# A change to a kernel

A Trainium2 kernel in Tile for eight cores. Each change is traced through the code before it is run; then its result is given, and at the end why.

## The inputs

From the reference program:

~~~python
kernel_name = 'mk_sandwich_d1_jaxref_r8_d74506'
~~~

The reference program's inputs, by name, type and shape, before any split over the cores:

~~~text
L0_attn_x: bfloat16 [16, 256, 128]
L0_attn_w_qkv: bfloat16 [384, 128]
L0_attn_b_qkv: bfloat16 [384]
L0_attn_w_o: bfloat16 [128, 128]
L0_attn_b_o: bfloat16 [128]
L0_ffn_Wqkv: bfloat16 [384, 128]
L0_ffn_bqkv: bfloat16 [384]
L0_ffn_Wo: bfloat16 [128, 128]
L0_ffn_bo: bfloat16 [128]
L0_ffn_g1: bfloat16 [128]
L0_ffn_be1: bfloat16 [128]
L0_ffn_g2: bfloat16 [128]
L0_ffn_be2: bfloat16 [128]
L0_ffn_Wg: bfloat16 [8, 128]
L0_ffn_W1: bfloat16 [8, 128, 512]
L0_ffn_b1: bfloat16 [8, 512]
L0_ffn_W2: bfloat16 [8, 512, 128]
L0_ffn_b2: bfloat16 [8, 128]
~~~

## The kernel

This version passes the check below.

~~~python
from contextlib import ExitStack
import ml_dtypes
import numpy as np
import concourse.bass as bass
import concourse.tile as tile
from concourse import mybir
from concourse.kernels.custom_comms.mesh import tile_mesh_allgather_device, tile_mesh_alltoall_device
F32 = mybir.dt.float32
BF16 = mybir.dt.bfloat16
F16 = mybir.dt.float16
ALU = mybir.AluOpType
AF = mybir.ActivationFunctionType
AX = mybir.AxisListType
EPS = 1e-5
GROUPS = [list(range(8))]
LN_EXP_SET = 6
CAP = 64
def input_shard_spec():
    return {"L0_attn_x": (("core_a", "core_b", "hbm"), None, None)}
def _consts():
    p = np.arange(128)
    eye = np.eye(128)
    pos = p % 8
    bf = np.zeros((128, 7, 128), np.float32)
    bf[:, 0] = eye
    bf[:, 1] = eye - 1.0 / 128
    bf[:, 2] = p[:, None] < p[None, :]
    bf[:, 3] = 1.0
    for r in range(8):
        bf[r, 4] = pos == r
        bf[r, 5] = -30000.0 * (pos != r)
    blk = np.zeros((128, 8, 64), np.float32)
    for r in range(8):
        blk[r, r] = 1.0
    for e in range(2):
        bf[e, 6, 64 * e : 64 * e + 64] = 1.0
    base = np.zeros((128, 2, 8), np.float32)
    base[0] = float(CAP) * np.arange(8)
    bf = np.concatenate([bf.reshape(128, -1), blk.reshape(128, -1), base.reshape(128, -1)], 1)
    f32 = np.zeros((128, 128 + 4 + 4 + 16 + 16), np.float32)
    f32[:, 0:128] = eye - 1.0 / 128
    for k in range(4):
        f32[:, 128 + k] = (p % 32) // 8 == k
        f32[:, 132 + k] = p + 128 * k
    f32[:, 136:152] = np.tile(float(CAP) * np.arange(8), 2)[None, :]
    f32[:, 152:168] = np.tile(8.0 - np.arange(8), 2)[None, :]
    h = np.zeros((128, 512 + 256), np.float16)
    h[:, :512] = np.arange(512)[None, :]
    h[:, 512:640] = eye
    h[:, 640:768] = 1.0
    return bf.astype(ml_dtypes.bfloat16), f32, h
def kernel(tc: tile.TileContext, ins: dict, outs: list) -> None:
    nc = tc.nc
    out = outs[0]
    x = ins["L0_attn_x"]
    cb_np, cf_np, ch_np = _consts()
    cb_d = nc.inline_tensor(cb_np, name="cb")
    cf_d = nc.inline_tensor(cf_np, name="cf")
    ch_d = nc.inline_tensor(ch_np, name="ch")
    V, A, G, T = nc.vector, nc.scalar, nc.gpsimd, nc.tensor
    with (
        tc.tile_pool(name="const", bufs=1) as cp,
        tc.tile_pool(name="work", bufs=1) as wk,
        tc.tile_pool(name="rot", bufs=3) as rot,
        tc.tile_pool(name="psa", bufs=2, space=bass.MemoryType.PSUM) as psa,
        tc.tile_pool(name="psp", bufs=1, space=bass.MemoryType.PSUM) as psp,
        ExitStack() as st1,
    ):
        A.add_instruction(
            mybir.InstLoadActFuncSet(
                name=nc.get_next_instruction_name(), engine=mybir.EngineType.Activation,
                act_func_set_id=LN_EXP_SET, ins=[], outs=[],
            )
        )
        psb = st1.enter_context(tc.tile_pool(name="psb", bufs=2, space=bass.MemoryType.PSUM))
        def acc(dt=F32, n=512):
            return psa.tile([128, n], dt, name="acc", tag="acc")
        def bank(which, dt=F32, n=512):
            return psp.tile([128, n], dt, name=which, tag=which)
        def wt(shape, dt, name):
            return wk.tile(shape, dt, name=name)
        x0 = wt([128, 4, 128], BF16, "x0")
        nc.sync.dma_start(out=x0[:].rearrange("p b d -> p (b d)"), in_=x[:, :, :].rearrange("s (n b) d -> (s n) (b d)", b=4))
        cb = cp.tile([128, cb_np.shape[1]], BF16, name="cb")
        nc.scalar.dma_start(out=cb[:, 0:256], in_=cb_d[:, 0:256])
        ident, cen, tri, ones_b, mskl, mskr = (cb[:, 128 * k : 128 * k + 128] for k in range(6))
        blk = cb[:, 896 : 896 + 512]
        base16 = cb[:, 1408:1424]
        blkT = cb[:, 768:896]
        wq1 = cp.tile([128, 3, 128], BF16, name="wq1")
        nc.scalar.dma_start(out=wq1[:], in_=ins["L0_attn_w_qkv"][:, :].rearrange("(t p) d -> p t d", p=128))
        brow = cp.tile([12, 128], BF16, name="brow")
        nc.sync.dma_start(out=brow[0:3, :], in_=ins["L0_attn_b_qkv"][:].rearrange("(t p) -> t p", p=128))
        cf = cp.tile([128, cf_np.shape[1]], F32, name="cf")
        G.dma_start(out=cf[:, 128:], in_=cf_d[:, 128:])
        wo1 = cp.tile([128, 128], BF16, name="wo1")
        nc.scalar.dma_start(out=wo1[:], in_=ins["L0_attn_w_o"][:, :])
        nc.sync.dma_start(out=brow[3:6, :], in_=ins["L0_ffn_bqkv"][:].rearrange("(t p) -> t p", p=128))
        wq2 = cp.tile([128, 3, 128], BF16, name="wq2")
        G.dma_start(out=wq2[:], in_=ins["L0_ffn_Wqkv"][:, :].rearrange("(t p) d -> p t d", p=128))
        wo2 = cp.tile([128, 128], BF16, name="wo2")
        G.dma_start(out=wo2[:], in_=ins["L0_ffn_Wo"][:, :])
        wg = cp.tile([8, 128], BF16, name="wg")
        G.dma_start(out=wg[:], in_=ins["L0_ffn_Wg"][:, :])
        G.dma_start(out=cf[:, 0:128], in_=cf_d[:, 0:128])
        for k, nm in enumerate(("L0_attn_b_o", "L0_ffn_bo", "L0_ffn_g1", "L0_ffn_be1")):
            nc.sync.dma_start(out=brow[6 + k : 7 + k, :], in_=ins[nm][:].unsqueeze(0))
        nc.sync.dma_start(out=cb[:, 256:], in_=cb_d[:, 256:])
        gb = cp.tile([128, 4, 128], BF16, name="gb")
        for k, nm in enumerate(("L0_ffn_g1", "L0_ffn_be1", "L0_ffn_g2", "L0_ffn_be2")):
            nc.sync.dma_start(out=gb[:, k, :], in_=ins[nm][:].partition_broadcast(128))
        ch = cp.tile([128, ch_np.shape[1]], F16, name="ch")
        nc.sync.dma_start(out=ch[:], in_=ch_d[:, :])
        iota, ident16, ones16 = ch[:, 0:512], ch[:, 512:640], ch[:, 640:768]
        b1p = cp.tile([128, 4, 128], BF16, name="b1p")
        G.memset(b1p[:], 0.0)
        nc.sync.dma_start(out=b1p[0:8, :, :], in_=ins["L0_ffn_b1"][:, :].rearrange("(k e) (c f) -> (e c) k f", e=2, c=4))
        b2p = cp.tile([128, 4, 128], BF16, name="b2p")
        G.memset(b2p[:], 0.0)
        nc.sync.dma_start(out=b2p[0:2, :, :], in_=ins["L0_ffn_b2"][:, :].rearrange("(k e) d -> e k d", e=2))
        w1 = cp.tile([128, 8, 512], BF16, name="w1")
        nc.sync.dma_start(out=w1[:], in_=ins["L0_ffn_W1"][:, :, :].rearrange("e d f -> d e f"))
        w2 = cp.tile([128, 32, 128], BF16, name="w2")
        nc.sync.dma_start(out=w2[:], in_=ins["L0_ffn_W2"][:, :, :].rearrange("e (c p) d -> p (e c) d", p=128))
        epsc = cp.tile([128, 1], F32, name="epsc")
        V.memset(epsc[:], EPS)
        def moments(src, n, name):
            st = wt([128, n, 6], F32, name + "_st")
            mv = wt([128, n, 2], F32, name + "_mv")
            for b in range(n):
                V.bn_stats(out=st[:, b, :], in_=src[:, b, :])
            for b in range(n):
                V.bn_aggr(out=mv[:, b, :], in_=st[:, b, :])
            return mv
        def rstd(mv, n, name):
            ln = wt([128, n], F32, name + "_ln")
            rs = wt([128, n], F32, name + "_rs")
            A.activation(out=ln[:], in_=mv[:, :, 1], func=AF.Ln, bias=epsc[:])
            A.activation(out=rs[:], in_=ln[:], func=AF.Exp, scale=-0.5)
            return rs
        def stats(src, n, name):
            mv = moments(src, n, name)
            return mv, rstd(mv, n, name)
        def norm(eng, dst, src, mv, rs, b):
            eng.tensor_scalar(
                out=dst, in0=src, scalar1=mv[:, b, 0:1], scalar2=rs[:, b : b + 1], op0=ALU.subtract, op1=ALU.mult
            )
        turn = iter(range(100))
        def crit(dt=F32, n=512):
            return bank("po%d" % (next(turn) % 2), dt, n)
        a32 = wt([128, 4, 128], F32, "a32")
        a16 = wt([128, 4, 128], BF16, "a16")
        alo = wt([128, 4, 128], BF16, "alo")
        def cpt(shape, dt, name):
            return cp.tile(shape, dt, name=name)
        bc, bcb = cpt([128, 12], F32, "bc"), cpt([128, 12], BF16, "bcb")
        wo1T, wq2T, wo2T = cpt([128, 128], BF16, "wo1T"), cpt([128, 3, 128], BF16, "wq2T"), cpt([128, 128], BF16, "wo2T")
        wgT, wgp, bo2c = cpt([128, 8], BF16, "wgT"), cpt([128, 8], F32, "wgp"), cpt([128, 1], F32, "bo2c")
        bo1p, bo2p = cpt([128, 128], BF16, "bo1p"), cpt([128, 128], BF16, "bo2p")
        gch, gcl, goh, gol = (cpt([128, 8], BF16, n) for n in ("gch", "gcl", "goh", "gol"))
        colb, lc = cpt([128, 2, 128], BF16, "colb"), cpt([128, 8], F32, "lc")
        G.memset(bo1p[:], 0.0)
        G.memset(bo2p[:], 0.0)
        def prep():
            pb = acc(BF16, 1024)
            T.transpose(pb[:, 0:12], brow[:], ident[0:12, 0:12])
            pw = acc()
            T.matmul(pw[:, 0:128], lhsT=wo1[:], rhs=cen, start=True, stop=True)
            A.copy(out=bc[:, 0:10], in_=pb[:, 0:10])
            A.copy(out=bcb[:, 0:10], in_=pb[:, 0:10])
            A.copy(out=wo1T[:], in_=pw[:, 0:128])
            yield
            pw = acc()
            T.matmul(pw[0:1, 0:128], lhsT=bcb[:, 2:3], rhs=wo1T[:], start=True, stop=False)
            T.matmul(pw[0:1, 0:128], lhsT=bcb[:, 6:7], rhs=cen, start=False, stop=True)
            A.copy(out=bo1p[0:1, :], in_=pw[0:1, 0:128])
            yield
            pt = acc(BF16, 1024)
            for t in range(3):
                T.transpose(pt[:, 128 * t : 128 * t + 128], wq2[:, t, :], ident)
            V.tensor_copy(out=wq2T[:].rearrange("p t e -> p (t e)"), in_=pt[:, 0:384])
            yield
            pb = acc(BF16, 1024)
            T.transpose(pb[:, 0:128], wo2[:], ident)
            T.transpose(pb[:, 128:136], wg[:], ident[0:8, 0:8])
            V.tensor_copy(out=wo2T[:], in_=pb[:, 0:128])
            V.tensor_copy(out=wgT[:], in_=pb[:, 128:136])
            V.tensor_scalar(out=wgp[:], in0=pb[:, 128:136], scalar1=bc[:, 8:9], scalar2=None, op0=ALU.mult)
            V.tensor_copy(out=colb[:, 1, :], in_=bc[:, 9:10].to_broadcast([128, 128]))
            yield
            pw = acc()
            T.matmul(pw[:, 0:8], lhsT=cf[:, 0:128], rhs=wgp[:], start=True, stop=True)
            V.tensor_copy(out=gch[:], in_=pw[:, 0:8])
            V.tensor_tensor(out=gcl[:], in0=pw[:, 0:8], in1=gch[:], op=ALU.subtract)
            yield
            pw = acc()
            T.matmul(pw[0:1, 0:128], lhsT=bcb[:, 5:6], rhs=wo2T[:], start=True, stop=False)
            T.matmul(pw[0:1, 0:128], lhsT=bcb[:, 7:8], rhs=ident, start=False, stop=True)
            V.tensor_copy(out=bo2p[0:1, :], in_=pw[0:1, 0:128])
            pw = acc()
            T.matmul(pw[:, 0:1], lhsT=wo2T[:], rhs=bcb[:, 5:6], start=True, stop=True)
            V.tensor_tensor(out=bo2c[:], in0=pw[:, 0:1], in1=bc[:, 7:8], op=ALU.add)
            V.tensor_copy(out=colb[:, 0, :], in_=bo2c[:].to_broadcast([128, 128]))
            yield
            pw = acc()
            T.matmul(pw[:, 0:8], lhsT=wo2[:], rhs=gch[:], start=True, stop=False)
            T.matmul(pw[:, 0:8], lhsT=wo2[:], rhs=gcl[:], start=False, stop=True)
            V.tensor_copy(out=goh[:], in_=pw[:, 0:8])
            V.tensor_tensor(out=gol[:], in0=pw[:, 0:8], in1=goh[:], op=ALU.subtract)
            pw = acc()
            T.matmul(pw[:, 0:8], lhsT=colb[:, 1, :], rhs=wgT[:], start=True, stop=True)
            V.tensor_copy(out=lc[:], in_=pw[:, 0:8])
            yield
        kT = wt([128, 512], BF16, "kT")
        qb = wt([128, 512], BF16, "qb")
        q4 = wt([128, 4, 512], BF16, "q4")
        vA = wt([128, 4, 16, 9], BF16, "vA")
        G.memset(vA[:, :, :, 8:9], 1.0)
        aT3 = wt([128, 2, 4, 64], BF16, "aT")
        aT = aT3[:].rearrange("p s b t -> p (s b t)")
        wq1T = cp.tile([128, 3, 128], BF16, name="wq1T")
        bc1 = cp.tile([128, 3], F32, name="bc1")
        pieces = prep()
        pqk = {}
        def masked_q(cs):
            for k in range(4):
                V.tensor_scalar(out=q4[:, k, cs], in0=qb[:, cs], scalar1=cf[:, 128 + k : 129 + k], scalar2=None, op0=ALU.mult)
        def qk(s, pq, pk):
            cs = slice(256 * s, 256 * s + 256)
            T.matmul(pq[:, 0:256], lhsT=wq1T[:, 0, :], rhs=aT[:, cs], start=True, stop=True)
            T.matmul(pk[:, 0:256], lhsT=wq1T[:, 1, :], rhs=aT[:, cs], start=True, stop=True)
            A.activation(out=kT[:, cs], in_=pk[:, 0:256], func=AF.Identity, bias=bc1[:, 1:2])
            V.tensor_scalar(out=qb[:, cs], in0=pq[:, 0:256], scalar1=bc1[:, 0:1], scalar2=None, op0=ALU.add)
        def values(s):
            pv = acc()
            for m in range(2):
                t = 2 * s + m
                T.matmul(pv[:, 128 * m : 128 * m + 128], lhsT=aT[:, 128 * t : 128 * t + 128], rhs=wq1T[:, 2, :], start=True, stop=True)
            V.tensor_copy(out=vA[:, 2 * s : 2 * s + 2, :, 0:8], in_=pv[:, 0:256].rearrange("p (t h c) -> p t h c", t=2, h=16))
        def setup():
            pt = crit(BF16, 1024)
            for t in range(3):
                T.transpose(pt[:, 128 * t : 128 * t + 128], wq1[:, t, :], ident)
            mv, rs = stats(x0, 4, "ln0")
            A.copy(out=wq1T[:].rearrange("p t e -> p (t e)"), in_=pt[:, 0:384])
            pb = acc(BF16, 1024)
            T.transpose(pb[:, 0:3], brow[0:3, :], ident[0:3, 0:3])
            A.copy(out=bc1[:], in_=pb[:, 0:3])
            for b in range(4):
                norm(V, a16[:, b, :], x0[:, b, :], mv, rs, b)
            pt = crit(BF16, 1024)
            for b in range(4):
                T.transpose(pt[:, 128 * b : 128 * b + 128], a16[:, b, :], ident)
            for s in range(2):
                (V.tensor_copy if s == 0 else A.copy)(
                    out=aT3[:, s], in_=pt[:, 0:512].rearrange("p (b s n) -> p s b n", b=4, s=2)[:, s],
                )
            next(pieces)
            big = [psb.tile([128, 1024], F32, name="pqk", tag="big") for _ in range(2)]
            qk(0, big[0], big[1])
            masked_q(slice(0, 128))
            qk(1, crit(), crit())
            values(0)
            scores(0)
            scores(1)
            next(pieces)
            masked_q(slice(256, 384))
            values(1)
            return mv, rs
        SC1 = float(1.0 / np.sqrt(np.float32(128)))
        SC2 = float(1.0 / np.sqrt(32.0))
        sct = {}
        steps = [(s, ip, m) for s in range(2) for ip in range(2) for m in range(2)]
        def scores(n):
            g, (s, ip, m) = n // 8, steps[n % 8]
            sc = sct[n] = psb.tile([128, 1024], F32, name="sc", tag="big")
            for i2 in range(2):
                i = 2 * ip + i2
                T.matmul(
                    sc[:, 512 * i2 : 512 * i2 + 512].rearrange("p (j l) -> p j l", j=4),
                    lhsT=kT[32 * i : 32 * i + 32, 256 * s + 128 * m : 256 * s + 128 * m + 128],
                    rhs=q4[32 * i : 32 * i + 32, :, 256 * s + 128 * g : 256 * s + 128 * g + 128],
                    start=True, stop=True, tile_position=(32 * i, 0),
                )
        hTs, pos = {}, {}
        def heads(g, s):
            po = pos.pop((g, s))
            pov = po[:, 0:144].rearrange("p (h c) -> p h c", h=16)
            rc = wt([128, 16], F32, "rc%d%d" % (g, s))
            V.reciprocal(out=rc[:], in_=pov[:, :, 8])
            hd = wt([128, 16, 8], BF16, "hd%d%d" % (g, s))
            V.tensor_tensor(out=hd[:], in0=pov[:, :, 0:8], in1=rc[:].unsqueeze(2).to_broadcast([128, 16, 8]), op=ALU.mult)
            return hd
        def turn_heads(g, s, hd):
            pt = acc(BF16, 1024)
            T.transpose(pt[:, 0:128], hd[:].rearrange("p h c -> p (h c)"), ident)
            V.tensor_copy(
                out=hTs[g][:].rearrange("p (b s n) -> p s b n", b=2, s=2)[:, s],
                in_=pt[:, 0:128].rearrange("p (b n) -> p b n", b=2),
            )
        def step(n, mid=None):
            g, (s, ip, m) = n // 8, steps[n % 8]
            if n % 8 == 0:
                hTs[g] = wt([128, 256], BF16, "hT%d" % g)
            if (ip, m) == (0, 0):
                pos[g, s] = bank("po%d" % s)
            e = rot.tile([128, 8, 128], BF16, name="ex", tag="ex")
            A.activation(out=e[:].rearrange("p j l -> p (j l)"), in_=sct.pop(n)[:], func=AF.Exp, scale=SC1)
            if n + 2 < 16:
                scores(n + 2)
            if mid:
                mid()
            pov = pos[g, s][:, 0:144].rearrange("p (h c) -> p h c", h=16)
            for ij in range(8):
                h = 8 * ip + ij
                T.matmul(
                    pov[:, h, :], lhsT=e[:, ij, :], rhs=vA[:, 2 * s + m, h, :],
                    start=(ip == 0 and m == 0 and ij == 0), stop=(m == 1), skip_group_check=True,
                )
        prs, x1ss, lns = {}, {}, {}
        def residual(g, part):
            if part == 0:
                prs[g] = acc() if g == 0 else bank("po0")
            kw = dict(start=part == 0, stop=False, skip_group_check=True)
            prv = prs[g][:, 0:256].rearrange("p (b d) -> p b d", b=2)
            bs = slice(2 * g, 2 * g + 2)
            if part == 0:
                T.matmul(prv, lhsT=ident, rhs=a16[:, bs, :], **kw)
            elif part == 1:
                T.matmul(prv, lhsT=ident, rhs=alo[:, bs, :], **kw)
            else:
                T.matmul(prv, lhsT=ones_b, rhs=bo1p[:].unsqueeze(1).to_broadcast([128, 2, 128]), **kw)
        def project(g):
            prv = prs[g][:, 0:256].rearrange("p (b d) -> p b d", b=2)
            for b in range(2):
                T.matmul(
                    prv[:, b, :], lhsT=hTs[g][:, 128 * b : 128 * b + 128], rhs=wo1T[:], start=False, stop=True, skip_group_check=True
                )
            lns[g] = moments(prv, 2, "ln1%d" % g)
        def finish1(g):
            prv = prs[g][:, 0:256].rearrange("p (b d) -> p b d", b=2)
            rs = rstd(lns[g], 2, "ln1%d" % g)
            x1s = x1ss[g] = wt([128, 2, 128], F32, "x1s%d" % g)
            for b in range(2):
                V.scalar_tensor_tensor(
                    out=x1s[:, b, :], in0=prv[:, b, :], scalar=rs[:, b : b + 1], in1=x0[:, 2 * g + b, :], op0=ALU.mult, op1=ALU.add
                )
        def exchange(g, x1s):
            x1 = wt([128, 2, 128], F32, "x1%d" % g)
            tile_mesh_alltoall_device(
                tc, x1[:].rearrange("p b d -> p (b d)"), x1s[:].rearrange("p b d -> p (b d)"),
                pattern="R (s a S) f -> S (R s a) f", sizes={"S": 8, "R": 8, "s": 2, "a": 8}, replica_groups=GROUPS,
            )
            return x1
        g1b, be1b, g2b, be2b = (gb[:, k, :] for k in range(4))
        q2s, v2s = [], []
        for g in range(2):
            q2 = wt([128, 4, 256], BF16, "q2%d" % g)
            G.memset(q2[:], 0.0)
            v2 = wt([128, 2, 4, 33], BF16, "v2%d" % g)
            G.memset(v2[:, :, :, 32:33], 1.0)
            q2s.append(q2)
            v2s.append(v2)
        x1 = [None, None]
        ET = mybir.EngineType
        with tc.manual_schedule(engines={ET.PE, ET.Activation, ET.DVE}):
            mv, rs = setup()
            for b in range(4):
                norm(G, a32[:, b, :], x0[:, b, :], mv, rs, b)
                G.tensor_tensor(out=alo[:, b, :], in0=a32[:, b, :], in1=a16[:, b, :], op=ALU.subtract)
            hd = {}
            mids = {
                4: lambda: turn_heads(0, 0, hd[0]),
                8: lambda: turn_heads(0, 1, hd[1]),
                9: lambda: project(0),
                12: lambda: turn_heads(1, 0, hd[2]),
            }
            for n in range(16):
                step(n, mids.get(n))
                if n % 4 == 3:
                    hd[n // 4] = heads(n // 8, n // 4 % 2)
                if n < 2:
                    masked_q(slice(256 * n + 128, 256 * n + 256))
                if n < 5:
                    next(pieces, None)
                if n in (5, 6, 7):
                    residual(0, n - 5)
                elif n == 11:
                    finish1(0)
                    x1[0] = exchange(0, x1ss[0])
                elif n in (13, 14, 15):
                    residual(1, n - 13)
            turn_heads(1, 1, hd[3])
            project(1)
            finish1(1)
            x1[1] = exchange(1, x1ss[1])
        st1.close()
        psc = st1.enter_context(tc.tile_pool(name="psc", bufs=4, space=bass.MemoryType.PSUM))
        def layer2(g, x1):
            N = lambda nm: "%s%d" % (nm, g)
            def bk(tag, dt=F32, n=512):
                if g == 1:
                    return psc.tile([128, n], dt, name="cc", tag="cc")
                return acc(dt, n) if tag == "acc" else bank(tag, dt, n)
            ev = V.tensor_copy if g == 0 else A.copy
            mv, rs = stats(x1, 2, N("ln2"))
            c16 = wt([128, 2, 128], BF16, N("c16"))
            c32 = wt([128, 2, 128], F32, N("c32"))
            clo = wt([128, 2, 128], BF16, N("clo"))
            for b in range(2):
                norm(V, c16[:, b, :], x1[:, b, :], mv, rs, b)
            for b in range(2):
                norm(G, c32[:, b, :], x1[:, b, :], mv, rs, b)
                G.tensor_tensor(out=clo[:, b, :], in0=c32[:, b, :], in1=c16[:, b, :], op=ALU.subtract)
            pt = bk("acc", BF16, 1024)
            for b in range(2):
                T.transpose(pt[:, 128 * b : 128 * b + 128], c16[:, b, :], ident)
            cT = wt([128, 256], BF16, N("cT"))
            ev(out=cT[:], in_=pt[:, 0:256])
            pq = bk("acc")
            T.matmul(pq[:, 0:256], lhsT=wq2T[:, 0, :], rhs=cT[:], start=True, stop=True)
            pk = bk("acc")
            T.matmul(pk[:, 0:256], lhsT=wq2T[:, 1, :], rhs=cT[:], start=True, stop=True)
            q2, v2 = q2s[g], v2s[g]
            k2 = wt([128, 256], BF16, N("k2"))
            if g == 1:
                A.activation(out=k2[:], in_=pk[:, 0:256], func=AF.Identity, bias=bc[:, 4:5])
            else:
                V.tensor_scalar(out=k2[:], in0=pk[:, 0:256], scalar1=bc[:, 4:5], scalar2=None, op0=ALU.add)
            for h in range(4):
                ps = slice(32 * h, 32 * h + 32)
                if h == 3:
                    A.activation(out=q2[ps, h, :], in_=pq[ps, 0:256], func=AF.Identity, bias=bc[ps, 3:4])
                else:
                    V.tensor_scalar(out=q2[ps, h, :], in0=pq[ps, 0:256], scalar1=bc[ps, 3:4], scalar2=None, op0=ALU.add)
            pv = bk("acc")
            for b in range(2):
                T.matmul(pv[:, 128 * b : 128 * b + 128], lhsT=cT[:, 128 * b : 128 * b + 128], rhs=wq2T[:, 2, :], start=True, stop=True)
            ev(out=v2[:, :, :, 0:32], in_=pv[:, 0:256].rearrange("p (t h c) -> p t h c", t=2, h=4))
            po = bk("po1")
            pov = po[:, 0:264].rearrange("p (b h c) -> p b h c", b=2, h=4)
            h2 = wt([128, 2, 128], BF16, N("h2"))
            scs = []
            for b in range(2):
                sc = bk("acc")
                scs.append(sc)
                scv = sc[:].rearrange("p (h q) -> p h q", h=4)
                T.matmul(scv, lhsT=mskl, rhs=mskr.unsqueeze(1).to_broadcast([128, 4, 128]), start=True, stop=False)
                T.matmul(scv, lhsT=k2[:, 128 * b : 128 * b + 128], rhs=q2[:, :, 128 * b : 128 * b + 128], start=False, stop=True)
            for b in range(2):
                e = rot.tile([128, 4, 128], BF16, name="e2", tag="e2")
                A.activation(out=e[:].rearrange("p h q -> p (h q)"), in_=scs[b][:], func=AF.Exp, scale=SC2)
                for h in range(4):
                    T.matmul(
                        pov[:, b, h, :], lhsT=e[:, h, :], rhs=v2[:, b, h, :],
                        start=(b == 0 and h == 0), stop=True, skip_group_check=True,
                    )
            rc = wt([128, 2, 4], F32, N("rc2"))
            V.reciprocal(out=rc[:], in_=pov[:, :, :, 32])
            V.tensor_tensor(
                out=h2[:].rearrange("p b (h c) -> p b h c", h=4), in0=pov[:, :, :, 0:32],
                in1=rc[:].unsqueeze(3).to_broadcast([128, 2, 4, 32]), op=ALU.mult,
            )
            pt = bk("acc", BF16, 1024)
            for b in range(2):
                T.transpose(pt[:, 128 * b : 128 * b + 128], clo[:, b, :], ident)
            cTl = wt([128, 256], BF16, N("cTl"))
            ev(out=cTl[:], in_=pt[:, 0:256])
            pr = bk("po0")
            prv = pr[:, 0:256].rearrange("p (b d) -> p b d", b=2)
            for b in range(2):
                T.matmul(prv[:, b, :], lhsT=ident, rhs=c16[:, b, :], start=(b == 0), stop=False, skip_group_check=True)
                T.matmul(prv[:, b, :], lhsT=ident, rhs=clo[:, b, :], start=False, stop=False, skip_group_check=True)
                T.matmul(prv[:, b, :], lhsT=ones_b, rhs=bo2p[:], start=False, stop=False, skip_group_check=True)
            h2T = wt([128, 2, 128], BF16, N("h2T"))
            pt = bk("acc", BF16, 1024)
            for b in range(2):
                T.transpose(pt[:, 128 * b : 128 * b + 128], h2[:, b, :], ident)
            ev(out=h2T[:].rearrange("p b d -> p (b d)"), in_=pt[:, 0:256])
            for b in range(2):
                T.matmul(prv[:, b, :], lhsT=h2T[:, b, :], rhs=wo2T[:], start=False, stop=True, skip_group_check=True)
            pg = bk("po1")
            pgv = pg[:, 0:16].rearrange("p (b e) -> p b e", b=2)
            for b in range(2):
                bs = slice(128 * b, 128 * b + 128)
                kw = dict(skip_group_check=True)
                T.matmul(pgv[:, b, :], lhsT=cT[:, bs], rhs=gch[:], start=(b == 0), stop=False, **kw)
                T.matmul(pgv[:, b, :], lhsT=cT[:, bs], rhs=gcl[:], start=False, stop=False, **kw)
                T.matmul(pgv[:, b, :], lhsT=cTl[:, bs], rhs=gch[:], start=False, stop=False, **kw)
                T.matmul(pgv[:, b, :], lhsT=colb[:, 0, :], rhs=gch[:], start=False, stop=False, **kw)
                T.matmul(pgv[:, b, :], lhsT=h2T[:, b, :], rhs=goh[:], start=False, stop=False, **kw)
                T.matmul(pgv[:, b, :], lhsT=h2T[:, b, :], rhs=gol[:], start=False, stop=True, **kw)
            mv, rs = stats(prv, 2, N("ln3"))
            u = wt([128, 2, 128], F32, N("u"))
            y16 = wt([128, 2, 128], BF16, N("y16"))
            for b in range(2):
                V.scalar_tensor_tensor(out=u[:, b, :], in0=prv[:, b, :], scalar=mv[:, b, 0:1], in1=g1b, op0=ALU.subtract, op1=ALU.mult)
            lg = wt([128, 2, 8], F32, N("lg"))
            mx = wt([128, 2], F32, N("mx"))
            mi = wt([128, 2], F32, N("mi"))
            oh = wt([128, 2, 8], BF16, N("oh"))
            sl = wt([128, 2, 8], F32, N("sl"))
            slot = wt([128, 2], F32, N("slot"))
            rank8 = cf[:, 152:168].rearrange("p (b e) -> p b e", b=2)
            bc8 = lambda t: t[:].unsqueeze(2).to_broadcast([128, 2, 8])
            for b in range(2):
                V.scalar_tensor_tensor(out=lg[:, b, :], in0=pgv[:, b, :], scalar=rs[:, b : b + 1], in1=lc[:], op0=ALU.mult, op1=ALU.add)
            V.tensor_reduce(out=mx[:], in_=lg[:], axis=AX.X, op=ALU.max)
            for b in range(2):
                V.scalar_tensor_tensor(out=lg[:, b, :], in0=lg[:, b, :], scalar=mx[:, b : b + 1], in1=rank8[:, b, :], op0=ALU.is_ge, op1=ALU.mult)
            V.tensor_reduce(out=mi[:], in_=lg[:], axis=AX.X, op=ALU.max)
            V.tensor_tensor(out=oh[:], in0=rank8, in1=bc8(mi), op=ALU.is_equal)
            for b in range(2):
                V.scalar_tensor_tensor(out=y16[:, b, :], in0=u[:, b, :], scalar=rs[:, b : b + 1], in1=be1b, op0=ALU.mult, op1=ALU.add)
            pp = bk("po1")
            ppv = pp[:, 0:16].rearrange("p (b e) -> p b e", b=2)
            T.matmul(pp[:, 0:16], lhsT=ones_b, rhs=base16, start=True, stop=False, skip_group_check=True)
            T.matmul(pp[:, 0:16], lhsT=tri, rhs=oh[:].rearrange("p b e -> p (b e)"), start=False, stop=False, skip_group_check=True)
            T.matmul(ppv[:, 1, :], lhsT=ones_b, rhs=oh[:, 0, :], start=False, stop=True, skip_group_check=True)
            V.tensor_tensor(out=sl[:], in0=ppv, in1=oh[:], op=ALU.mult)
            V.tensor_reduce(out=slot[:], in_=sl[:], axis=AX.X, op=ALU.add)
            D = wt([128, 2, 512], BF16, N("D"))
            dg = wt([128, 2, 128], F16, N("dg"))
            for b in range(2):
                V.tensor_scalar(out=D[:, b, :], in0=iota, scalar1=slot[:, b : b + 1], scalar2=None, op0=ALU.is_equal)
            for b in range(2):
                G.tensor_scalar(out=dg[:, b, :], in0=ident16, scalar1=slot[:, b : b + 1], scalar2=None, op0=ALU.mult)
            pd = bk("acc")
            for b in range(2):
                T.matmul(pd[:], lhsT=y16[:, b, :], rhs=D[:, b, :], start=(b == 0), stop=(b == 1))
            xd = wt([128, 512], BF16, N("xd"))
            A.copy(out=xd[:, 0:256], in_=pd[:, 0:256])
            V.tensor_copy(out=xd[:, 256:512], in_=pd[:, 256:512])
            ps = bk("po1")
            T.matmul(ps[:, 0:256], lhsT=ones16, rhs=dg[:].rearrange("p b t -> p (b t)"), start=True, stop=True)
            slb = wt([128, 256], F16, N("slb"))
            A.copy(out=slb[:], in_=ps[:, 0:256])
            DT = wt([128, 4, 256], BF16, N("DT"))
            for k in range(4):
                V.tensor_scalar(out=DT[:, k, :], in0=slb[:], scalar1=cf[:, 132 + k : 133 + k], scalar2=None, op0=ALU.is_equal)
            osb = wt([128, 4, 128], BF16, N("osb"))
            pm = bk("po0")
            pmv = pm[:, 0:256].rearrange("p (b d) -> p b d", b=2)
            for b in range(2):
                T.matmul(pmv[:, b, :], lhsT=ident, rhs=y16[:, b, :], start=(b == 0), stop=False, skip_group_check=True)
            hes = {}
            def up(k):
                ph = bk("acc")
                T.matmul(ph[:], lhsT=b1p[:, k, :], rhs=blk, start=True, stop=False, skip_group_check=True)
                for e2 in range(2):
                    e = 2 * k + e2
                    for c in range(4):
                        o = 256 * e2 + 64 * c
                        T.matmul(
                            ph[:, o : o + 64], lhsT=w1[:, e, 128 * c : 128 * c + 128], rhs=xd[:, 64 * e : 64 * e + 64],
                            start=False, stop=(e2 == 1 and c == 3), skip_group_check=True,
                        )
                he = hes[k] = rot.tile([128, 2, 4, 64], BF16, name="he", tag="he")
                hev = he[:].rearrange("p e c t -> p (e c t)")
                A.activation(out=hev, in_=ph[:], func=AF.Relu)
            def down(k):
                po = bk("po1")
                T.matmul(po[:, 0:128], lhsT=blkT, rhs=b2p[:, k, :], start=True, stop=False, skip_group_check=True)
                for c in range(4):
                    for e2 in range(2):
                        T.matmul(
                            po[64 * e2 : 64 * e2 + 64, 0:128], lhsT=hes[k][:, e2, c, :], rhs=w2[:, 4 * (2 * k + e2) + c, :],
                            start=False, stop=(c == 3), tile_position=(0, 64 * e2), skip_group_check=True,
                        )
                (V.tensor_copy if k % 2 else A.copy)(out=osb[:, k, :], in_=po[:, 0:128])
            def combine(k):
                for b in range(2):
                    T.matmul(
                        pmv[:, b, :], lhsT=DT[:, k, 128 * b : 128 * b + 128], rhs=osb[:, k, :],
                        start=False, stop=(k == 3), skip_group_check=True,
                    )
            up(0)
            up(1)
            for k in range(4):
                down(k)
                if k + 2 < 4:
                    up(k + 2)
                if k:
                    combine(k - 1)
            combine(3)
            z = wt([128, 2, 128], F32, N("z"))
            mv, rs = stats(pmv, 2, N("ln4"))
            z4 = wt([128, 2, 128], F32, N("z4"))
            for b in range(2):
                V.scalar_tensor_tensor(out=z[:, b, :], in0=pmv[:, b, :], scalar=mv[:, b, 0:1], in1=g2b, op0=ALU.subtract, op1=ALU.mult)
            for b in range(2):
                V.scalar_tensor_tensor(out=z4[:, b, :], in0=z[:, b, :], scalar=rs[:, b : b + 1], in1=be2b, op0=ALU.mult, op1=ALU.add)
            mv, rs = stats(z4, 2, N("ln5"))
            for b in range(2):
                V.tensor_scalar(out=z4[:, b, :], in0=z4[:, b, :], scalar1=mv[:, b, 0:1], scalar2=None, op0=ALU.subtract)
            fin = wt([128, 2, 128], BF16, N("fin"))
            for b in range(2):
                V.scalar_tensor_tensor(out=fin[:, b, :], in0=z4[:, b, :], scalar=rs[:, b : b + 1], in1=x1[:, b, :], op0=ALU.mult, op1=ALU.add)
            return fin
        def gather(g, fin):
            al = wt([128, 8, 256], BF16, "al%d" % g)
            tile_mesh_allgather_device(tc, al[:], fin[:].rearrange("p b d -> p (b d)"), "R p f -> S p R f", replica_groups=GROUPS)
            ov = out[:, :, :].rearrange("s (a R g b) d -> g (s a) R (b d)", R=8, a=8, g=2)[g]
            for k in range(2):
                (nc.sync, nc.gpsimd if g == 0 else nc.scalar)[k].dma_start(out=ov[:, 4 * k : 4 * k + 4], in_=al[:, 4 * k : 4 * k + 4, :])
        for g in range(2):
            gather(g, layer2(g, x1[g]))
~~~

## The check

Each version is built for the chip and then run in the instruction-level simulator with its race detector on. The run must end, and the outputs must be finite and agree with the reference within bounds. A version can fail by a data race, a semaphore race, a deadlock, NaN or inf, wrong values, a read of memory that it has not written, or a refusal by the build. The simulator fills memory that was never written with NaN and refuses most reads of bytes that still belong to an earlier tile. Tile gives a tile its slot at its first write; tiles of one tag take their slots in the order in which the code first writes them, while other ready work may be reordered; a deadlock over slots is found when the kernel is built.

## Change 1, to the kernel above

~~~diff
--- before.py
+++ after.py
@@ -150,12 +150,13 @@
             return bank("po%d" % (next(turn) % 2), dt, n)
         a32 = wt([128, 4, 128], F32, "a32")
         a16 = wt([128, 4, 128], BF16, "a16")
-        alo = wt([128, 4, 128], BF16, "alo")
+        alo = wt([128, 2, 128], BF16, "alo")
         def cpt(shape, dt, name):
             return cp.tile(shape, dt, name=name)
         bc, bcb = cpt([128, 12], F32, "bc"), cpt([128, 12], BF16, "bcb")
         wo1T, wq2T, wo2T = cpt([128, 128], BF16, "wo1T"), cpt([128, 3, 128], BF16, "wq2T"), cpt([128, 128], BF16, "wo2T")
         wgT, wgp, bo2c = cpt([128, 8], BF16, "wgT"), cpt([128, 8], F32, "wgp"), cpt([128, 1], F32, "bo2c")
+        bo1b = cpt([128, 128], F32, "bo1b")
         bo1p, bo2p = cpt([128, 128], BF16, "bo1p"), cpt([128, 128], BF16, "bo2p")
         gch, gcl, goh, gol = (cpt([128, 8], BF16, n) for n in ("gch", "gcl", "goh", "gol"))
         colb, lc = cpt([128, 2, 128], BF16, "colb"), cpt([128, 8], F32, "lc")
@@ -173,7 +174,11 @@
             pw = acc()
             T.matmul(pw[0:1, 0:128], lhsT=bcb[:, 2:3], rhs=wo1T[:], start=True, stop=False)
             T.matmul(pw[0:1, 0:128], lhsT=bcb[:, 6:7], rhs=cen, start=False, stop=True)
-            A.copy(out=bo1p[0:1, :], in_=pw[0:1, 0:128])
+            V.tensor_copy(out=bo1p[0:1, :], in_=pw[0:1, 0:128])
+            yield
+            pw = acc()
+            T.matmul(pw[:, 0:128], lhsT=ones_b, rhs=bo1p[:], start=True, stop=True)
+            V.tensor_copy(out=bo1b[:], in_=pw[:, 0:128])
             yield
             pt = acc(BF16, 1024)
             for t in range(3):
@@ -298,7 +303,7 @@
                 out=hTs[g][:].rearrange("p (b s n) -> p s b n", b=2, s=2)[:, s],
                 in_=pt[:, 0:128].rearrange("p (b n) -> p b n", b=2),
             )
-        def step(n, mid=None):
+        def step(n):
             g, (s, ip, m) = n // 8, steps[n % 8]
             if n % 8 == 0:
                 hTs[g] = wt([128, 256], BF16, "hT%d" % g)
@@ -308,8 +313,6 @@
             A.activation(out=e[:].rearrange("p j l -> p (j l)"), in_=sct.pop(n)[:], func=AF.Exp, scale=SC1)
             if n + 2 < 16:
                 scores(n + 2)
-            if mid:
-                mid()
             pov = pos[g, s][:, 0:144].rearrange("p (h c) -> p h c", h=16)
             for ij in range(8):
                 h = 8 * ip + ij
@@ -318,32 +321,38 @@
                     start=(ip == 0 and m == 0 and ij == 0), stop=(m == 1), skip_group_check=True,
                 )
         prs, x1ss, lns = {}, {}, {}
-        def residual(g, part):
+        def residual(part):
             if part == 0:
-                prs[g] = acc() if g == 0 else bank("po0")
+                prs[1] = bank("po0")
             kw = dict(start=part == 0, stop=False, skip_group_check=True)
-            prv = prs[g][:, 0:256].rearrange("p (b d) -> p b d", b=2)
-            bs = slice(2 * g, 2 * g + 2)
+            prv = prs[1][:, 0:256].rearrange("p (b d) -> p b d", b=2)
             if part == 0:
-                T.matmul(prv, lhsT=ident, rhs=a16[:, bs, :], **kw)
+                T.matmul(prv, lhsT=ident, rhs=a16[:, 2:4, :], **kw)
             elif part == 1:
-                T.matmul(prv, lhsT=ident, rhs=alo[:, bs, :], **kw)
+                T.matmul(prv, lhsT=ident, rhs=alo[:], **kw)
             else:
                 T.matmul(prv, lhsT=ones_b, rhs=bo1p[:].unsqueeze(1).to_broadcast([128, 2, 128]), **kw)
         def project(g):
+            if g == 0:
+                prs[0] = acc()
             prv = prs[g][:, 0:256].rearrange("p (b d) -> p b d", b=2)
             for b in range(2):
                 T.matmul(
-                    prv[:, b, :], lhsT=hTs[g][:, 128 * b : 128 * b + 128], rhs=wo1T[:], start=False, stop=True, skip_group_check=True
+                    prv[:, b, :], lhsT=hTs[g][:, 128 * b : 128 * b + 128], rhs=wo1T[:],
+                    start=(g == 0), stop=True, skip_group_check=True,
                 )
+            if g == 0:
+                r1 = wt([128, 2, 128], F32, "r1")
+                V.tensor_tensor(out=r1[:], in0=prv, in1=a32[:, 0:2, :], op=ALU.add)
+                prv = r1
+            prs[g] = prv
             lns[g] = moments(prv, 2, "ln1%d" % g)
         def finish1(g):
-            prv = prs[g][:, 0:256].rearrange("p (b d) -> p b d", b=2)
             rs = rstd(lns[g], 2, "ln1%d" % g)
             x1s = x1ss[g] = wt([128, 2, 128], F32, "x1s%d" % g)
             for b in range(2):
                 V.scalar_tensor_tensor(
-                    out=x1s[:, b, :], in0=prv[:, b, :], scalar=rs[:, b : b + 1], in1=x0[:, 2 * g + b, :], op0=ALU.mult, op1=ALU.add
+                    out=x1s[:, b, :], in0=prs[g][:, b, :], scalar=rs[:, b : b + 1], in1=x0[:, 2 * g + b, :], op0=ALU.mult, op1=ALU.add
                 )
         def exchange(g, x1s):
             x1 = wt([128, 2, 128], F32, "x1%d" % g)
@@ -367,29 +376,32 @@
             mv, rs = setup()
             for b in range(4):
                 norm(G, a32[:, b, :], x0[:, b, :], mv, rs, b)
-                G.tensor_tensor(out=alo[:, b, :], in0=a32[:, b, :], in1=a16[:, b, :], op=ALU.subtract)
+                if b < 2:
+                    G.tensor_tensor(out=a32[:, b, :], in0=a32[:, b, :], in1=bo1b[:], op=ALU.add)
+                else:
+                    G.tensor_tensor(out=alo[:, b - 2, :], in0=a32[:, b, :], in1=a16[:, b, :], op=ALU.subtract)
             hd = {}
-            mids = {
+            posts = {
                 4: lambda: turn_heads(0, 0, hd[0]),
                 8: lambda: turn_heads(0, 1, hd[1]),
                 9: lambda: project(0),
                 12: lambda: turn_heads(1, 0, hd[2]),
             }
             for n in range(16):
-                step(n, mids.get(n))
+                step(n)
+                if n in posts:
+                    posts[n]()
                 if n % 4 == 3:
                     hd[n // 4] = heads(n // 8, n // 4 % 2)
                 if n < 2:
                     masked_q(slice(256 * n + 128, 256 * n + 256))
-                if n < 5:
+                if n < 6:
                     next(pieces, None)
-                if n in (5, 6, 7):
-                    residual(0, n - 5)
-                elif n == 11:
+                if n == 11:
                     finish1(0)
                     x1[0] = exchange(0, x1ss[0])
                 elif n in (13, 14, 15):
-                    residual(1, n - 13)
+                    residual(n - 13)
             turn_heads(1, 1, hd[3])
             project(1)
             finish1(1)
~~~

### Trace

1. The diff, hunk by hunk.
 - `alo` shrinks from `[128, 4, 128]` to `[128, 2, 128]` BF16, and a new const tile `bo1b`, `[128, 128]` F32, appears under its own tag.
 - `prep()`: the `bo1p` row copy moves from A to V. A new piece is inserted: `pw = acc()`, a matmul of `ones_b` by `bo1p`, `V.tensor_copy(out=bo1b[:], ...)`, `yield`.
 - `step` loses `mid`.
 - `residual` serves only group 1, in bank `po0`, with `alo[:]`.
 - `project(0)` takes a fresh `acc()`, uses `start=(g == 0)`, and adds `a32[:, 0:2, :]` into a new tile `r1`. `prs[g]` becomes a view.
 - `finish1` reads `prs[g][:, b, :]`.
 - The G loop adds `bo1b` into `a32` for b = 0, 1 and forms `alo[:, b - 2, :]` for b = 2, 3.
 - `mids` becomes `posts`, called after `step(n)`. The piece loop runs for `n < 6`, and `residual(0, ...)` goes away.

2. Shapes of `alo`. The writes are at b = 2 and 3, so indices 0 and 1. The only read is `rhs=alo[:]`, 2 × 128 columns, against a `prv` of `[128, 2, 128]`. It pairs with `a16[:, 2:4, :]`, so block 2 meets `alo` index 0. Indices agree.

3. Count of pieces. `prep()` now yields after (1) `bc`/`wo1T`, (2) `bo1p`, (3) `bo1b`, (4) `wq2T`, (5) `wo2T`/`wgT`, (6) `gch`, (7) `bo2p`/`colb`, (8) `goh`/`lc`. `setup()` calls `next(pieces)` twice, and that function is not in the diff. The loop with `if n < 6` adds six calls. Two plus six is eight, so every piece is emitted.

4. Who writes `bo1b`, and when? The only write is `V.tensor_copy(out=bo1b[:], in_=pw[:, 0:128])` in piece 3. In `setup()` the first `next(pieces)`, after the `aT3` copies, runs piece 1. The second, after `scores(1)`, runs piece 2 and stops at the yield just after the `bo1p` copy. Piece 3 is therefore emitted by the `next(pieces, None)` of n = 0, after `step(0)` and `masked_q(slice(128, 256))`.

5. Who reads `bo1b`, and when? Straight after `mv, rs = setup()` comes the loop `for b in range(4)`, and at b = 0 it issues `G.tensor_tensor(out=a32[:, b, :], in0=a32[:, b, :], in1=bo1b[:], op=ALU.add)`. The same happens at b = 1. Both come before `for n in range(16)` is entered, hence before the n = 0 call of step 4. The two reads stand ahead of the only write in trace order.

6. Can something else have filled those bytes? The nearby memsets name `bo1p[:]` and `bo2p[:]`; there is no memset or DMA of `bo1b`. The name is close to `bo1p`, but it is a separate tile with a separate tag in `cp` with `bufs=1`. Nothing under that name is written before b = 0.

7. Could scheduling put the write first? Tile derives its dependencies from the access history as instructions are traced. At the G read the history of `bo1b` holds no write, so no read-after-write edge is made. The later V write acquires a write-after-read edge against the two G reads instead, which places it after them. PE, Activation and DVE are under `manual_schedule` in code order, and G is free to reorder, but only within its edges. The read therefore lands before the write on every schedule. The tile does not even have a slot at that point, since a slot comes with the first write. Whichever stage notices, the content is a read of memory nothing wrote.

8. Does the edge form a deadlock instead? The G add needs `a32` from `norm(G, ...)`, which needs `x0`, `mv`, `rs`, all produced in `setup()`. The V write waits on G, and G waits on nothing that V issues afterwards. No cycle shows in these lines.

9. Consequence if execution went on: `a32[:, 0:2, :]` would carry NaN, then `r1`, its moments and `x1s0` would too. That is downstream of the unwritten read.

10. `project(0)` in PSUM. Two matmuls each have `start=True` in the same bank, at columns 0:128 and 128:256. The second clears the bank's written bits but not its data, per the Trainium skill's PSUM page. No later matmul accumulates on this tile, so both halves keep their values. `V.tensor_tensor` takes one PSUM input (`prv`) and one SBUF input (`a32`), which VectorE allows.

11. Group 1 in `project` keeps `start=False`. `residual(0)` at n = 13 opens `po0` with `start=True` over all 256 columns, so the sums at the end accumulate. `pos[1, 0]` used `po0` for n = 8 to 11, and `heads(1, 0)` reads it after n = 11. The bank is released before n = 13.

12. The `posts` order. At n = 4, `hd[0]` exists from n = 3; at n = 8, `hd[1]` exists from n = 7; at n = 9, `hTs[0]` has both halves; at n = 12, `hd[2]` exists from n = 11. `prs[0]` is set at n = 9 before `finish1(0)` at n = 11. The `acc` tiles from these calls are each consumed by a V read issued right after, so two slots suffice.

13. New matmul operands: `ones_b` is `cb[:, 384:512]`, loaded by the sync DMA of `cb[:, 256:]` issued before `prep()`. `bo1p` is BF16, fully zeroed by G with row 0 from piece 2. The product is a legal broadcast into 128 columns of one bank; the copy of an F32 PSUM row to BF16 SBUF on V is legal too.

14. Weighing. Counts, banks, slots and shapes close. The one fault is that `bo1b` is read by GpSimd at b = 0 and b = 1 while its sole write is emitted at n = 0 of the later loop. It is certain on every schedule and precedes any NaN or wrong value it would cause. The forecast is a failure by a read of memory that was never written.

Verdict before the run: it reads memory that it has not written, or goes out of bounds (chance of passing: 3 in 100).

### Result

The version read memory that it had not written, or went out of bounds.

~~~text
concourse.bass_interp.WorkerFailure: Worker process crashed during simulation: 1 (exit code 1), 2 (exit code 1), 3 (exit code 1), 4 (exit code 1), 5 (exit code 1), 6 (exit code 1), 7 (exit code 1), 8 (exit code 1)
Worker 1 raised RuntimeError: Attempt to read data for sbuf tensor bo1b_168 (id: 33) accessed memory that's uninitialized
(The other workers' errors are in this exception's `raised`, and on stderr.)
~~~

## Trying a fix

Steps 4 to 7 found it: the message's `bo1b_168` is the tile `bo1b`, which the GpSimd adds at b = 0 and 1 read before piece 3 writes it at n = 0. Drawing piece 3 at the end of `setup()` puts its only write before both reads.

~~~diff
--- before.py
+++ after.py
@@ -272,4 +272,5 @@
             masked_q(slice(256, 384))
             values(1)
+            next(pieces)
             return mv, rs
         SC1 = float(1.0 / np.sqrt(np.float32(128)))
~~~

The write of `bo1b` is now traced before the GpSimd reads, so they wait for it. Eight pieces remain: three in `setup()`, five at n = 0 to 4, and the call at n = 5 returns None. The extra `acc` tile needs only the release of piece 2's, already copied by VectorE. The remaining risk is a later fault hidden by the crash, such as in `project(0)` or `r1`, but the order and the arithmetic there recount well. Chance of passing: 91 in 100.

The patched version passed the check.

The run confirms that piece 3, drawn in `setup()`, puts the write of `bo1b` ahead of its reads; the patched version was not run on a chip. The patch cures the fault and keeps every edit of the change. It gives up piece 3's place after `step(0)`: in manual order its matmul and its VectorE copy now precede that step. Pieces 4 to 8 each move one step earlier as well, from n = 1 to 5 to n = 0 to 4. A `next(pieces)` directly after `mv, rs = setup()` would give the same trace order.

## Why change 1 failed

The deciding rule comes from the language's tracking of accesses as they are traced: a read waits only for writes traced before it. In the passing kernel the loop after `setup()` was safe in its place, because it read only `x0`, the statistics, `a32` and `a16`, each written before its read in trace order: `a32` by the `norm(G, ...)` in the loop itself, the others before the loop.

A chip would be harmed too: GpSimd would add whatever bytes lay there into `a32`, which feeds `r1` (not run).

The trace in hindsight. The forecast was right. Steps 4 and 5 decided it. Two small statements are false. The first is in step 1: "`prs[g]` becomes a view". For g = 0 it is the tile `r1`; only for g = 1 is it a view. The second is in step 8, which counts `x0` among what `setup()` produces: `x0` is loaded by `nc.sync.dma_start` near the start of the kernel, and only `mv` and `rs` come from `setup()`; the absence of a cycle stands. The count of eight pieces recounts correctly, as do the `po0` and `alo` indices. The pass of the patched version, with the other edits kept, supports steps 10 to 13 in the simulator only.

To carry over. When a change adds a tile that one piece of a generator writes, count the `next` calls that come before its first reader in code order. A reader traced ahead of that piece gets no dependency on it.
